# A change to a kernel

A Trainium2 kernel in raw Bass. Each change is traced through the code before it is run; then its result is given, and at the end why.

## The inputs

From the reference program:

~~~python
kernel_name = 'mk_sandwich_d1_jaxref_r8_91a45b'
~~~

The reference program's inputs, by name, type and shape:

~~~text
L0_attn_hidden_states: float32 [4, 512, 512]
L0_attn_q_codes: int32 [512, 4096]
L0_attn_q_scales: float32 [4, 4096]
L0_attn_k_codes: int32 [512, 1024]
L0_attn_k_scales: float32 [4, 1024]
L0_attn_v_codes: int32 [512, 1024]
L0_attn_v_scales: float32 [4, 1024]
L0_attn_o_codes: int32 [4096, 512]
L0_attn_o_scales: float32 [32, 512]
L0_ffn_gate_w: int32 [1376, 512]
L0_ffn_gate_s: float32 [1376]
L0_ffn_up_w: int32 [1376, 512]
L0_ffn_up_s: float32 [1376]
L0_ffn_down_w: int32 [512, 1376]
L0_ffn_down_s: float32 [512]
~~~

## The kernel

This version passes the check below. Parts that the changes do not touch are left out, as marked.

~~~python
from contextlib import ExitStack
import concourse.bass as bass
from concourse import mybir
F32 = mybir.dt.float32
F16 = mybir.dt.float16
I32 = mybir.dt.int32
ALU = mybir.AluOpType
ACT = mybir.ActivationFunctionType
AX = mybir.AxisListType.X
P = 128
NB, S, D = 4, 512, 512
NH, NKV, HD = 32, 8, 128
GS = 128
HG = NH // NKV
KT = D // P
TT = S // P
NT = NB * TT
UNITS = NKV * NB
QW, KW = HG * HD, HD
GW = QW + 2 * KW
DFF = 1376
FT = -(-DFF // P)
FLAST = DFF - (FT - 1) * P
EPS = 1e-5
X_UP = 16.0
W_UP = 1024.0
P_UP = 4096.0
O_UP = 16.0
H_DOWN = 1.0 / 16.0
QK_UP = 16.0
SCORE_SCALE = float(HD) ** -0.5 / (QK_UP * QK_UP)
MASKED = 32768.0
# ... lines 33 to 37 left out
PW = 1280
# ... lines 39 to 41 left out
START = ("K", "V", "Q0", "Q1", "Q2", "Q3")
def sequence(slots):
    return tuple(x for pieces in slots for x in ("O0", "O1", "O2") + pieces + ("O3",))
def made(U, r, h, slots, back=0):
# ... lines 46 to 48 left out
    for piece in slots[h - back]:
        if piece[0] in "KVQ":
            at = names.index(piece)
            upto = [name for name in names[:at + 1] if name[0] in "KVQ"]
            result.append((U + 1, 1 - r, piece, at % 2, pieces_before(U) + len(upto),
                           act_before(U) + sum(map(act_takes, upto))))
    return result
def pieces_before(U):
    return len(START) * (U + 1)
def outs_before(U):
    return 16 * U - 4
def act_takes(piece):
    return 1 if piece == "V" else 2
def act_before(U):
    return 11 * (U + 1)
def rope_index(V, piece):
    return 5 * V + (0 if piece == "K" else 1 + int(piece[1]))
def after(eng, sem, value):
    if isinstance(value, int) and value <= 0:
        return
# ... lines 69 to 75 stand in the diff
        def sem(name):
            return ctx.enter_context(nc.semaphore(name))
        def psum(name, shape):
            return ctx.enter_context(nc.psum_tensor(name, shape, F32))
        def sb(name, shape, dt, where=ctx):
            return where.enter_context(nc.sbuf_tensor(name, shape, dt))
        ps_s = psum("ps_s", [P, 3, 512])
        ps_o = psum("ps_o", [P, 512])
        ps_t = psum("ps_t", [P, 2, 512])
# ... lines 85 to 89 left out
        ffn_w = sb("ffn_w", [P, 2 * KT * DFF + FT * D], F16)
        gate_w = ffn_w[:, 0:KT * DFF].rearrange("p (k f) -> p k f", k=KT)
        up_w = ffn_w[:, KT * DFF:2 * KT * DFF].rearrange("p (k f) -> p k f", k=KT)
        down_w = ffn_w[:, 2 * KT * DFF:].rearrange("p (k d) -> p k d", k=FT)
        xs = ffn_w[:, 0:2 * NT * D].bitcast(F32).rearrange("p (t d) -> p t d", d=D)
        gate_f = sb("gate_f", [P, FT], F32)
        up_f = sb("up_f", [P, FT], F32)
        down_f = sb("down_f", [P, D], F32)
        ident = sb("ident", [P, P], F32)
        stats = sb("stats", [P, 4, 6], F32)
        mv = sb("mv", [P, 4, 2], F32)
        ve = sb("ve", [P, 4], F32)
        rstd = sb("rstd", [P, 4], F32)
# ... lines 103 to 107 left out
        w_hi = sb("w_hi", [P, 2 * KT, GW], F16, att)
        w_lo = sb("w_lo", [P, 2 * KT, GW], F16, att)
        wo = sb("wo", [P, 2 * HG, D], F16, att)
        wo_scale = sb("wo_scale", [P, NH, KT], F32, att)
        w_code = sb("w_code", [P, 2, GW], I32, att)
        w_scale = sb("w_scale", [P, 2, GW], F32, att)
        o_code = sb("o_code", [P, 2, D], I32, att)
        w_val = sb("w_val", [P, GW], F32, att)
# ... lines 116 to 121 left out
        prob = sb("prob", [P, 2, PW], F32, att)
# ... lines 123 to 128 left out
        mask_f = sb("mask_f", [P, P], F32, att)
        big_id = sb("big_id", [P, P], F16, att)
        mask = sb("mask", [P, P], F16, att)
        neg_max = sb("neg_max", [P, 2, TT], F32, att)
        exp_bias = sb("exp_bias", [P, 2, TT], F32, att)
        exp_sum = sb("exp_sum", [P, 2, TT], F32, att)
        inv_sum = sb("inv_sum", [P, 2, TT], F32, att)
        att.close()
        silu = sb("silu", [P, 2, S], F32)
        hid = sb("hid", [P, 2, S], F32)
        h_hi = sb("h_hi", [P, FT, S], F16)
# ... lines 140 to 145 stand in the diff
        o_in = [sem("o_in0"), sem("o_in1")]
        ffn_in = sem("ffn_in")
        sc_in = sem("sc_in")
        res_in = [sem("res_in0"), sem("res_in1")]
        out_dma = [sem(f"out_dma{i}") for i in range(TT)]
        pool_passed = sem("pool_passed")
        sp_passed = sem("sp_passed")
        half_set = sem("half_set")
        y_zero = sem("y_zero")
        sc_cv = sem("sc_cv")
        mask_set = sem("mask_set")
# ... lines 157 to 162 stand in the diff
        xt_lo = sem("xt_lo")
        w_cent = sem("w_cent")
        w_prod = sem("w_prod")
        w_hid = sem("w_hid")
        w_lod = sem("w_lod")
        o_cent = sem("o_cent")
        piece_ps = sem("piece_ps")
        piece_act = sem("piece_act")
# ... lines 171 to 181 left out
        t_ps = sem("t_ps")
# ... lines 183 to 197 left out
        m_xhi = sem("m_xhi")
        m_xlo = sem("m_xlo")
        g_ps = sem("g_ps")
        u_ps = sem("u_ps")
        silu_done = sem("silu_done")
        hid_done = sem("hid_done")
        h_hid = sem("h_hid")
        h_lod = sem("h_lod")
# ... lines 206 to 211 stand in the diff
            def load_x(b):
                sp.dma_start(xs[:, b * TT:(b + 1) * TT, :],
                             x[b].rearrange("(t p) d -> p t d", p=P)).then_inc(x_in[b], 16)
            def load_w(n, buf):
# ... lines 216 to 242 stand in the diff
            for m in range(2):
                load_o(m, m)
            load_w(4, 0)
# ... lines 246 to 256 stand in the diff
                load_o(U + 5, (r + 1) % 2)
            with sp.Fori(0, UNITS // 2 - 1) as p:
                for r in range(2):
                    unit(2 * p + r, r)
            def load_res(t):
                after(sp, m_res, t - 1)
                sp.dma_start(xres[:, t % 2, :], x[t // TT, (t % TT) * P:(t % TT + 1) * P, :]).then_inc(res_in[t % 2], 16)
            sp.wait_ge(rot_sum, 5 * UNITS)
            for t in range(TT):
                load_res(t)
            for c in range(NB):
# ... lines 268 to 270 left out
                for i in range(TT):
                    t = c * TT + i
                    sp.wait_ge(out_rdy, t + 1)
                    sp.dma_start(out[t // TT, (t % TT) * P:(t % TT + 1) * P, :], z[:, i, :]).then_inc(out_dma[i], 16)
            for i in range(TT):
                sp.wait_ge(out_dma[i], 16 * NB)
        @block.gpsimd
        def _(pool):
            pool.memset(minus_half[:, :], -0.5).then_inc(half_set, 1)
            pool.wait_ge(half_set, 1)
# ... lines 281 to 288 stand in the diff
                pool.wait_ge(w_cent, n - KT + 1)
                pool.tensor_tensor(w_val[:, :], w_val[:, :], w_scale[:, buf, :], ALU.mult).then_inc(w_prod, 1)
            def rotate(V, vpar, piece, acted, taken):
                buf = rope_index(vpar, piece) % 2
                pool.wait_ge(piece_act, acted)
                pool.tensor_tensor(swap[:, buf, :], swap[:, buf, :], sin[:, :], ALU.mult).then_inc(sin_done, 1)
                pool.wait_ge(piece_dve, taken)
                pool.wait_ge(sin_done, rope_index(V, piece) + 1)
                pool.tensor_tensor(rot[:, buf, :], rot[:, buf, :], swap[:, buf, :], ALU.add).then_inc(rot_sum, 1)
            def normalise(n, hp):
                pool.wait_ge(inv_done, n + 1)
                pool.sem_inc(pool_passed)
                for group in GROUPS:
                    for i in group:
                        a = P_AT[i]
                        t = prob[:, hp, a:a + (i + 1) * P]
                        pool.tensor_scalar(t, t, inv_sum[:, hp, i:i + 1], P_UP, ALU.mult, ALU.mult).then_inc(norm_done, 1)
# ... lines 306 to 326 stand in the diff
            full = (FT - 1) * P
            pool.dma_start(down_w[:, 0:FT - 1, :], down_t[0:full, :].rearrange("(k p) f -> p k f", p=P)).then_inc(ffn_in, 16)
            pool.dma_start(down_w[0:FLAST, FT - 1, :], down_t[full:DFF, :]).then_inc(ffn_in, 16)
            def power(q):
                pool.wait_ge(m_ve, q + 1)
                pool.tensor_tensor(rstd[:, q % 4:q % 4 + 1], ve[:, q % 4:q % 4 + 1], minus_half[:, 0:1],
                                   ALU.pow).then_inc(m_rstd, 1)
            def unit(U, r, slots, last=False, first=False):
                for h in range(HG):
                    if not (first and h == 0):
# ... lines 337 to 339 left out
                    if not (last and h == HG - 1):
                        normalise(U * HG + h + 1, (h + 1) % 2)
# ... lines 342 to 347 left out
            unit(0, 0, FULL, first=True)
            unit(1, 1, FULL)
            with pool.Fori(1, UNITS // 2 - 1) as p:
                for r in range(2):
                    unit(2 * p + r, r, FULL)
            unit(UNITS - 2, 0, FULL)
            unit(UNITS - 1, 1, LAST, last=True)
            for q in range(2 * TT, 3 * NT):
                power(q)
        @block.scalar
# ... lines 358 to 364 stand in the diff
                act.activation(flat(wo[:, bass.ds(m & (2 * HG - 1), 1), :]), o_code[:, buf, :], ACT.Copy,
                               bias=-8.0).then_inc(o_cent, 1)
            def xt_high(b):
                for t in range(b * TT, (b + 1) * TT):
                    act.wait_ge(xt_ps, t + 1)
                    act.activation(x_hi[:, :, t * P:(t + 1) * P],
                                   ps_t[:, t % 2, :].rearrange("p (k c) -> p k c", k=KT),
                                   ACT.Copy, scale=X_UP).then_inc(xt_hi, 1)
            def rope_high(V, vpar, piece):
                buf = rope_index(vpar, piece) % 2
                if piece == "K":
                    dst = k_hi[:, vpar, :]
                    after(act, s_ps, (V - 1) * HG * NG)
                else:
                    dst = q_hi[:, int(piece[1]), :]
                    after(act, s_ps, ((V - 1) * HG + int(piece[1]) + 1) * NG)
                act.wait_ge(rot_sum, rope_index(V, piece) + 1)
                act.activation(dst, rot[:, buf, :], ACT.Copy).then_inc(rot_hi, 1)
            def take(V, vpar, piece, bank, n):
                act.wait_ge(piece_ps, n + 1)
                if piece == "V":
                    after(act, ot_ps, (V - 1) * HG)
                    act.activation(v_hi[:, vpar, :], ps_p[:, bank, :], ACT.Copy,
                                   scale=1.0 / (X_UP * W_UP)).then_inc(piece_act, 1)
                else:
                    buf = rope_index(vpar, piece) % 2
                    after(act, rot_sum, rope_index(V, piece) - 1)
                    act.activation(swap[0:64, buf, :], ps_p[64:128, bank, :], ACT.Copy).then_inc(piece_act, 1)
                    act.activation(swap[64:128, buf, :], ps_p[0:64, bank, :], ACT.Copy).then_inc(piece_act, 1)
            def start_piece(j):
                take(0, 0, START[j], j % 2, j)
                if j and START[j - 1] != "V":
                    rope_high(0, 0, START[j - 1])
            def exps(n, hp):
                act.wait_ge(bias_done, n + 1)
                after(act, t_ps, (n - 1) * NG)
                for group in GROUPS:
                    for i in group:
                        bank, col = S_AT[i]
                        w = (i + 1) * P
                        act.activation(prob[:, hp, P_AT[i]:P_AT[i] + w], ps_s[:, bank, col:col + w], ACT.Exp,
                                       bias=exp_bias[:, hp, i:i + 1], scale=SCORE_SCALE,
                                       accum_out=exp_sum[:, hp, i:i + 1]).then_inc(exp_done, 1)
            def pt_high(n, g):
                act.wait_ge(t_ps, n * NG + g + 1)
                after(act, ot_ps, n)
                for i in GROUPS[g]:
                    bank, col = T_AT[i]
                    act.activation(pt_hi[:, 0:i + 1, i * P:(i + 1) * P],
                                   ps_t[:, bank, col:col + (i + 1) * P].rearrange("p (j c) -> p j c", j=i + 1),
                                   ACT.Copy).then_inc(pt_hid, 1)
            def ot_high(n, hp):
                act.wait_ge(ot_ps, n + 1)
                after(act, o_ps, (n - 1) * KT)
                act.activation(ot_hi[:, hp, :], ps_o[:, :], ACT.Copy, scale=O_UP / P_UP).then_inc(ot_hid, 1)
            def xn_high(t, bank):
# ... lines 421 to 454 stand in the diff
                    if h == 3 and not last:
                        after(act, o_ps, outs_before(U) + 4)
                        o_centre(U + 4, r % 2)
                    pt_high(n, 0)
                    if h == 2 and not last:
                        act.wait_ge(piece_ps, pieces_before(U))
                        w_high(U + 5)
                    pt_high(n, 1)
                    pt_high(n, 2)
                    if not (first and h == 0):
# ... lines 465 to 467 left out
                    if not (last and h == HG - 1):
                        exps(n + 1, (h + 1) % 2)
                    for V, vpar, piece, bank, taken, acted in made(U, r, h, slots):
                        take(V, vpar, piece, bank, taken - 1)
                    for piece in slots[h]:
                        if piece[0] == "X":
                            xn_high(int(piece[1]), ps_p[:, sequence(slots).index(piece) % 2, :])
                    ot_high(n, h % 2)
            unit(0, 0, FULL, first=True)
            unit(1, 1, FULL)
# ... lines 478 to 487 stand in the diff
                act.wait_ge(hid_done, j + 1)
                after(act, d_ps, c * TT)
                act.activation(h_hi[0:rows, f, :], hid[0:rows, j % 2, :], ACT.Copy).then_inc(h_hid, 1)
            for c in range(NB):
                for f in range(FT):
                    j = c * FT + f
                    rows = P if f < FT - 1 else FLAST
                    if c + 1 < NB and f in (4, 6, 8, 10):
                        xn_high((c + 1) * TT + (f - 4) // 2, ps_t[:, 1, :])
                    act.wait_ge(g_ps, j + 1)
                    after(act, hid_done, j - 1)
                    act.activation(silu[0:rows, j % 2, :], gu_bank[2 * (j % 2)][0:rows, :], ACT.Silu,
                                   scale=gate_f[0:rows, f:f + 1]).then_inc(silu_done, 1)
                    if f:
                        hidden_high(c, f - 1)
                hidden_high(c, FT - 1)
        @block.tensor
        def _(pe):
# ... lines 506 to 512 stand in the diff
                    mm.then_inc(xt_ps, 1)
            def project(V, piece, bank):
                a = QW if piece == "K" else int(piece[1]) * HD
                w0 = ((V >> 2) & 1) * KT
                x0 = (V & (NB - 1)) * S
                for k in range(KT):
                    wh, wl = flat(w_hi[:, bass.ds(w0 + k, 1), a:a + HD]), flat(w_lo[:, bass.ds(w0 + k, 1), a:a + HD])
                    xh, xl = x_hi[:, k, bass.ds(x0, S)], x_lo[:, k, bass.ds(x0, S)]
# ... lines 521 to 524 left out
            def project_v(V, bank):
                w0 = ((V >> 2) & 1) * KT
                x0 = (V & (NB - 1)) * S
                a = QW + KW
                for i in range(TT):
                    o = ps_p[:, bank, i * HD:(i + 1) * HD]
                    for k in range(KT):
                        wh, wl = flat(w_hi[:, bass.ds(w0 + k, 1), a:a + HD]), flat(w_lo[:, bass.ds(w0 + k, 1), a:a + HD])
                        xh, xl = x_hi[:, k, bass.ds(x0 + i * P, P)], x_lo[:, k, bass.ds(x0 + i * P, P)]
# ... lines 534 to 537 left out
            def output(U, h, hp, nt, bank):
                w = flat(wo[:, bass.ds(((U >> 2) & 1) * HG + h, 1), nt * P:(nt + 1) * P])
                pe.matmul(ps_p[:, bank, :], w, ot_hi[:, hp, :], start=True, stop=False)
                pe.matmul(ps_p[:, bank, :], w, ot_lo[:, hp, :], start=False, stop=True).then_inc(o_ps, 1)
            def scores(n, U, upar, h, g):
                if g == 0:
                    pe.wait_ge(rot_lo, rope_index(U, f"Q{h}") + 1)
                    after(pe, exp_done, n * TT)
                for i in GROUPS[g]:
# ... lines 547 to 553 left out
                    mm = pe.matmul(ps_s[:, bank, col + i * P:col + w], big_id[:, :], mask[:, :],
                                   start=False, stop=True)
                mm.then_inc(s_ps, 1)
            def transposes(n, hp, g):
                pe.wait_ge(norm_done, n * TT + DONE[g])
                after(pe, pt_lod, n * TT + DONE[0] if g == 2 else n * TT)
                for i in GROUPS[g]:
                    bank, col = T_AT[i]
                    for j in range(i + 1):
                        mm = pe.transpose(ps_t[:, bank, col + j * P:col + (j + 1) * P],
                                          prob[:, hp, P_AT[i] + j * P:P_AT[i] + (j + 1) * P], ident[:, :])
                mm.then_inc(t_ps, 1)
            def attend(n, U, upar):
                pe.wait_ge(pt_lod, (n + 1) * TT)
                pe.wait_ge(piece_dve, pieces_before(U - 1) + 2)
                after(pe, ot_lod, n)
# ... lines 570 to 576 left out
            def turn_y(t, bank):
                for k in range(KT):
                    mm = pe.transpose(bank[:, k * P:(k + 1) * P],
                                      y[:, t // TT, k, (t % TT) * P:(t % TT + 1) * P], ident[:, :])
                mm.then_inc(y_ps, 1)
            def turn_xn(t, bank):
                pe.wait_ge(m_xn, t + 1)
                for k in range(KT):
                    mm = pe.transpose(bank[:, k * P:(k + 1) * P], xn[:, t % 2, k * P:(k + 1) * P], ident[:, :])
                mm.then_inc(m_xt, 1)
            def start_piece(j):
                after(pe, piece_dve, j - 1)
                if j == 0:
# ... lines 590 to 607 stand in the diff
                def bank_free():
                    if first and idx < 6:
                        return
                    ahead = (sequence(FULL)[-2:] + names)[idx]
                    if idx < 2:
                        outs, pieces = outs_before(U), pieces_before(U)
                    else:
                        outs = outs_before(U) + sum(q[0] == "O" for q in names[:idx - 1])
                        pieces = pieces_before(U) + sum(q[0] in "KVQ" for q in names[:idx - 1])
                    if ahead[0] == "O":
                        after(pe, o_add, outs)
# ... lines 619 to 624 left out
                def out_tile(n, h, nt):
                    nonlocal idx
                    if not (first and h == 0):
# ... lines 628 to 630 left out
                            output(U - 1, HG - 1, 1, nt, idx % 2)
                        else:
                            pe.wait_ge(o_cent, U + 4)
                            output(U, h - 1, (h - 1) % 2, nt, idx % 2)
                    idx += 1
                for h in range(HG):
                    n = U * HG + h
                    more = not (last and h == HG - 1)
                    nxt = (n + 1, U, r, h + 1) if h < HG - 1 else (n + 1, U + 1, (r + 1) % 2, 0)
                    if more:
                        scores(*nxt, 0)
                    transposes(n, h % 2, 0)
                    transposes(n, h % 2, 1)
                    if more:
                        scores(*nxt, 1)
                    out_tile(n, h, 0)
                    out_tile(n, h, 1)
                    if more:
                        scores(*nxt, 2)
                    transposes(n, h % 2, 2)
                    out_tile(n, h, 2)
                    for piece in slots[h]:
# ... lines 653 to 658 left out
                        else:
                            pe.wait_ge(w_lod, U + 5)
# ... lines 661 to 664 left out
            unit(0, 0, FULL, first=True)
# ... lines 666 to 679 left out
            for c in range(NB):
                for f in range(FT):
                    j = c * FT + f
                    rows = P if f < FT - 1 else FLAST
# ... lines 684 to 695 left out
                    after(pe, silu_done, j - 1)
                    after(pe, hid_done, j - 1)
                    for w, bank, done in ((gate_w, 2 * (j % 2), g_ps), (up_w, 2 * (j % 2) + 1, u_ps)):
# ... lines 699 to 704 left out
                for i in range(TT):
                    t = c * TT + i
                    after(pe, z_done, t - 1)
                    if t < 2:
                        pe.wait_ge(o_add, outs)
                    for f in range(FT):
                        rows = P if f < FT - 1 else FLAST
                        w = down_w[0:rows, f, :]
                        if i == 0:
                            pe.wait_ge(h_lod, c * FT + f + 1)
                        pe.matmul(ps_p[:, t % 2, :], h_hi[0:rows, f, i * P:(i + 1) * P], w, start=(f == 0), stop=False)
                        mm = pe.matmul(ps_p[:, t % 2, :], h_lo[0:rows, f, i * P:(i + 1) * P], w,
                                       start=False, stop=(f == FT - 1))
                    mm.then_inc(d_ps, 1)
        @block.vector
        def _(dve):
# ... lines 721 to 748 stand in the diff
                    dve.scalar_tensor_tensor(x_lo[:, :, t * P:(t + 1) * P],
                                             ps_t[:, t % 2, :].rearrange("p (k c) -> p k c", k=KT), X_UP,
                                             x_hi[:, :, t * P:(t + 1) * P], ALU.mult, ALU.subtract).then_inc(xt_lo, 1)
            def take(V, vpar, piece, bank, acted):
                dve.wait_ge(piece_act, acted)
                if piece == "V":
                    dve.scalar_tensor_tensor(v_lo[:, vpar, :], ps_p[:, bank, :], 1.0 / (X_UP * W_UP),
                                             v_hi[:, vpar, :], ALU.mult, ALU.subtract).then_inc(piece_dve, 1)
                else:
                    buf = rope_index(vpar, piece) % 2
                    after(dve, rot_lo, rope_index(V, piece) - 1)
                    dve.tensor_tensor(rot[:, buf, :], ps_p[:, bank, :], cos[:, :], ALU.mult).then_inc(piece_dve, 1)
            def rope_low(V, vpar, piece):
                buf = rope_index(vpar, piece) % 2
                hi, lo = (k_hi[:, vpar, :], k_lo[:, vpar, :]) if piece == "K" else \
                    (q_hi[:, int(piece[1]), :], q_lo[:, int(piece[1]), :])
                dve.wait_ge(rot_hi, rope_index(V, piece) + 1)
                dve.tensor_tensor(lo, rot[:, buf, :], hi, ALU.subtract).then_inc(rot_lo, 1)
            def start_piece(j):
                if j == 0:
                    dve.wait_ge(table_in, 64)
                take(0, 0, START[j], j % 2, sum(map(act_takes, START[:j + 1])))
                if j and START[j - 1] != "V":
                    rope_low(0, 0, START[j - 1])
            def add_output(U, h, nt, bank, n):
                dve.wait_ge(o_ps, n + 1)
                tile = flat(y[:, bass.ds(U & (NB - 1), 1), nt, :])
                scale = wo_scale[:, bass.ds(((U >> 2) & (NKV - 1)) * HG + h, 1), nt]
                dve.scalar_tensor_tensor(tile, ps_p[:, bank, :], scale, tile, ALU.mult, ALU.add).then_inc(o_add, 1)
# ... lines 778 to 783 left out
            def bias(n, hp):
                dve.wait_ge(max_done, (n + 1) * TT)
                after(dve, exp_done, (n - 1) * TT)
                dve.tensor_scalar(exp_bias[:, hp, :], neg_max[:, hp, :], SCORE_SCALE, None, ALU.mult).then_inc(bias_done, 1)
# ... lines 788 to 790 left out
            def pt_low(n, g):
                dve.wait_ge(pt_hid, n * TT + DONE[g])
                for i in GROUPS[g]:
                    bank, col = T_AT[i]
                    dve.tensor_tensor(pt_lo[:, 0:i + 1, i * P:(i + 1) * P],
                                      ps_t[:, bank, col:col + (i + 1) * P].rearrange("p (j c) -> p j c", j=i + 1),
                                      pt_hi[:, 0:i + 1, i * P:(i + 1) * P], ALU.subtract).then_inc(pt_lod, 1)
            def ot_low(n, hp):
                dve.wait_ge(ot_hid, n + 1)
# ... lines 800 to 832 stand in the diff
            step, asked = [0], [0]
            def link(ins):
                step[0] += 1
                ins.then_inc(m_step, 1)
                dve.wait_ge(m_step, step[0])
            def statistics(source):
                q = asked[0] % 4
                asked[0] += 1
                link(dve.bn_stats(stats[:, q, :], source))
                link(dve.bn_aggr(mv[:, q, :], stats[:, q, :]))
                dve.tensor_scalar(ve[:, q:q + 1], mv[:, q, 1:2], EPS, None, ALU.add).then_inc(m_ve, 1)
# ... lines 844 to 846 left out
            def into_rows(t, bank):
# ... lines 848 to 850 left out
                dve.tensor_scalar(rows_of(t), bank.rearrange("p (k c) -> p k c", k=KT), mv[:, q, 0:1],
                                  rstd[:, q:q + 1], ALU.subtract, ALU.mult).then_inc(y_read, 1)
# ... lines 853 to 858 left out
            def to_xn(t, q):
                dve.wait_ge(m_rstd, asked[0])
                after(dve, m_xt, t - 1)
                dve.tensor_scalar(xn[:, t % 2, :].rearrange("p (k c) -> p k c", k=KT), rows_of(t), mv[:, q, 0:1],
                                  rstd[:, q:q + 1], ALU.subtract, ALU.mult).then_inc(m_xn, 1)
            def xn_low(t, bank):
                dve.wait_ge(m_xhi, t + 1)
                dve.scalar_tensor_tensor(x_lo[:, :, t * P:(t + 1) * P], bank.rearrange("p (k c) -> p k c", k=KT), X_UP,
                                         x_hi[:, :, t * P:(t + 1) * P], ALU.mult, ALU.subtract).then_inc(m_xlo, 1)
            def unit(U, r, slots, last=False, first=False):
                names = sequence(slots)
                def out_tile(h, nt):
                    at = [i for i, name in enumerate(names) if name == f"O{nt}"][h]
                    before = outs_before(U) + h * KT + nt
                    if h:
                        add_output(U, h - 1, nt, at % 2, before)
                    elif not first:
                        add_output(U - 1, HG - 1, nt, at % 2, before)
                for h in range(HG):
# ... lines 878 to 894 left out
                    if not (first and h == 0):
                        for V, vpar, piece, bank, taken, acted in made(U, r, h, slots, 1):
                            if piece != "V":
                                rope_low(V, vpar, piece)
                    if more:
                        invert(n + 1, hp)
                    if h == 3 and not last:
                        w_low(U + 5)
# ... lines 903 to 916 left out
            unit(0, 0, FULL, first=True)
# ... lines 918 to 921 left out
            unit(UNITS - 2, 0, FULL)
            unit(UNITS - 1, 1, LAST, last=True)
            for nt in range(KT):
                add_output(UNITS - 1, HG - 1, nt, nt % 2, 4 * UNITS * HG - 4 + nt)
            def hidden_low(c, f):
                j = c * FT + f
                rows = P if f < FT - 1 else FLAST
                dve.wait_ge(h_hid, j + 1)
# ... lines 930 to 936 stand in the diff
                link(dve.tensor_scalar(z[:, i, :], z[:, i, :], mv[:, q, 0:1], rstd[:, q:q + 1],
                                       ALU.subtract, ALU.mult))
                zi = z[:, i, :].rearrange("p (k c) -> p k c", k=KT)
                dve.tensor_tensor(zi, zi, rows_of(t), ALU.add).then_inc(out_rdy, 1)
            for c in range(NB):
                for f in range(FT):
                    j = c * FT + f
                    rows = P if f < FT - 1 else FLAST
# ... lines 945 to 948 left out
                    after(dve, h_lod, j - 1)
                    dve.scalar_tensor_tensor(hid[0:rows, j % 2, :], gu_bank[2 * (j % 2) + 1][0:rows, :],
                                             up_f[0:rows, f:f + 1], silu[0:rows, j % 2, :],
                                             ALU.mult, ALU.mult).then_inc(hid_done, 1)
# ... lines 953 to 958 left out
                hidden_low(c, FT - 1)
                for i in range(TT):
                    t = c * TT + i
                    dve.wait_ge(d_ps, t + 1)
                    after(dve, out_dma[i], 16 * c)
                    dve.tensor_tensor(z[:, i, :], ps_p[:, t % 2, :], down_f[:, :], ALU.mult).then_inc(z_done, 1)
                    dve.wait_ge(z_done, t + 1)
                    finish(t, statistics(z[:, i, :]))
def rope_tables():
    import numpy as np
    f32 = np.float32
    inv = f32(1.0) / f32(10000.0) ** (np.arange(0, HD, 2, dtype=f32) / f32(HD))
    angle = np.arange(S, dtype=f32)[:, None] * inv[None, :]
    up = f32(QK_UP / (X_UP * W_UP))
    cos, sin = np.cos(angle).T * up, np.sin(angle).T * up
    return np.concatenate([cos, cos]).astype(f32), np.concatenate([-sin, sin]).astype(f32)
def halves(a):
# ... lines 976 to 981 stand in the diff
    from concourse.bass_utils import run_bass_kernel_spmd
    given = {k.replace("L0_", "").replace("attn_", "").replace("ffn_", ""): np.asarray(v) for k, v in inputs.items()}
# ... lines 984 to 996 stand in the diff
    }
    arrays = {k: np.ascontiguousarray(v) for k, v in arrays.items()}
    nc = bacc.Bacc("TRN2", target_bir_lowering=False, num_devices=1)
    args = [nc.dram_tensor(k, v.shape, mybir.dt.from_np(v.dtype), kind="ExternalInput").ap() for k, v in arrays.items()]
    out = nc.dram_tensor("out", (NB, S, D), F32, kind="ExternalOutput").ap()
    layer(nc, *args, out)
    return run_bass_kernel_spmd(nc, [arrays], core_ids=[0]).results[0]["out"]
~~~

## The check

Each version is built for the chip and then run in the instruction-level simulator with its race detector on. The run must end, and the outputs must be finite and agree with the reference within bounds. A version can fail by a data race, a semaphore race, a deadlock, NaN or inf, wrong values, a read of memory that it has not written, or a refusal by the build. The simulator fills memory that was never written with NaN and refuses most reads of bytes that still belong to an earlier tile.

## Change 1, to the kernel above

~~~diff
--- before.py
+++ after.py
@@ -69,7 +69,7 @@
     eng.wait_ge(sem, value)
 def flat(ap):
     return ap.rearrange("p a w -> p (a w)")
-def layer(nc, x, q_codes, q_scales, k_codes, k_scales, v_codes, v_scales, o_codes, o_scales,
+def layer(nc, x, w_codes, w_scales, o_codes, o_scales,
           gate_t, gate_s, up_t, up_s, down_t, down_s, cos_t, sin_t, ident_in, mask_in, out):
     ctx = ExitStack()
     with ctx:
@@ -140,6 +140,7 @@
         h_lo = sb("h_lo", [P, FT, S], F16)
         z = sb("z", [P, TT, D], F32)
         x_in = [sem(f"x_in{b}") for b in range(NB)]
+        x0_in = [sem(f"x0_in{i}") for i in range(TT)]
         const_in = sem("const_in")
         table_in = sem("table_in")
         w_in = [sem("w_in0"), sem("w_in1")]
@@ -157,6 +158,7 @@
         ln_stat = sem("ln_stat")
         ln_ve = sem("ln_ve")
         ln_rstd = sem("ln_rstd")
+        ln_first = sem("ln_first")
         ln_done = sem("ln_done")
         xt_ps = sem("xt_ps")
         xt_hi = sem("xt_hi")
@@ -206,6 +208,8 @@
         d_ps = sem("d_ps")
         z_done = sem("z_done")
         out_rdy = sem("out_rdy")
+        def w_product(n):
+            return prob[:, n % 2, 0:GW] if isinstance(n, int) and n < KT else w_val[:, :]
         block = ctx.enter_context(nc.Block())
         @block.sync
         def _(sp):
@@ -216,27 +220,27 @@
                 after(sp, w_prod, n - 1)
                 sp.sem_inc(sp_passed)
                 G, k = (n >> 2) & (NKV - 1), n & (KT - 1)
-                for codes, scales, at, width in ((q_codes, q_scales, 0, QW), (k_codes, k_scales, QW, KW),
-                                                 (v_codes, v_scales, QW + KW, KW)):
-                    sp.dma_start(w_code[:, buf, at:at + width],
-                                 codes[bass.ds(k * P, P), bass.ds(G * width, width)]).then_inc(w_in[buf], 16)
-                    sp.dma_start(w_scale[:, buf, at:at + width],
-                                 scales[bass.ds(k, 1), bass.ds(G * width, width)].to_broadcast([P, width])
-                                 ).then_inc(w_in[buf], 16)
+                sp.dma_start(w_code[:, buf, :],
+                             w_codes[bass.ds(G, 1), bass.ds(k * P, P), :].rearrange("a p w -> p (a w)")
+                             ).then_inc(w_in[buf], 16)
+                sp.dma_start(w_scale[:, buf, :],
+                             w_scales[bass.ds(G, 1), bass.ds(k, 1), :].rearrange("a k w -> (a k) w").to_broadcast([P, GW])
+                             ).then_inc(w_in[buf], 16)
             def load_o(m, buf):
                 after(sp, o_cent, m - 1)
                 sp.sem_inc(sp_passed)
                 H = m & (NH - 1)
                 sp.dma_start(o_code[:, buf, :], o_codes[bass.ds(H * P, P), :]).then_inc(o_in[buf], 16)
-            load_x(0)
+            for i in range(TT):
+                sp.dma_start(xs[:, i, :], x[0, i * P:(i + 1) * P, :]).then_inc(x0_in[i], 16)
             load_w(0, 0)
             sp.dma_start(ident[:, :], ident_in).then_inc(const_in, 16)
             load_w(1, 1)
+            load_w(2, 0)
+            load_w(3, 1)
             load_x(1)
             for t, src in ((cos, cos_t), (sin, sin_t), (mask_f, mask_in)):
                 sp.dma_start(t[:, :], src).then_inc(table_in, 16)
-            load_w(2, 0)
-            load_w(3, 1)
             load_x(2)
             load_x(3)
             sp.dma_start(wo_scale[:, :, :], o_scales).then_inc(table_in, 16)
@@ -246,11 +250,8 @@
             load_w(5, 1)
             for m in range(2, 5):
                 load_o(m, m % 2)
-            full = (FT - 1) * P
-            with nc.allow_non_contiguous_dma(reason="one scale of a partition each, 1376 of them"):
-                for t, src in ((gate_f, gate_s), (up_f, up_s)):
-                    sp.dma_start(t[:, 0:FT - 1], src[0:full].rearrange("(k p) -> p k", p=P)).then_inc(sc_in, 16)
-                    sp.dma_start(t[0:FLAST, FT - 1:FT], src[full:DFF].rearrange("(p a) -> p a", a=1)).then_inc(sc_in, 16)
+            for t, src in ((gate_f, gate_s), (up_f, up_s)):
+                sp.dma_start(t[:, :], src).then_inc(sc_in, 16)
             sp.dma_start(down_f[:, :], down_s.rearrange("(a d) -> a d", a=1).to_broadcast([P, D])).then_inc(sc_in, 16)
             def unit(U, r):
                 load_w(U + 6, r % 2)
@@ -281,8 +282,15 @@
             def rstd_batch(b):
                 pool.wait_ge(ln_ve, b + 1)
                 pool.tensor_tensor(rstd[:, :], ve[:, :], minus_half[:, :], ALU.pow).then_inc(ln_rstd, 1)
+            def norm_rows(b):
+                rstd_batch(b)
+                pool.wait_ge(ln_rstd, b + 1)
+                for i in range(TT):
+                    t = b * TT + i
+                    pool.tensor_scalar(xs[:, t, :], xs[:, t, :], mv[:, i, 0:1], rstd[:, i:i + 1],
+                                       ALU.subtract, ALU.mult).then_inc(ln_done, 1)
             def dequant_w(n, buf):
-                pool.wait_ge(w_in[buf], 96 * ((n >> 1) + 1))
+                pool.wait_ge(w_in[buf], 32 * ((n >> 1) + 1))
                 after(pool, w_lod, n)
                 pool.sem_inc(pool_passed)
                 pool.tensor_scalar(w_val[:, :], w_code[:, buf, :], -8.0, 1.0, ALU.add, ALU.mult).then_inc(w_cent, 1)
@@ -306,21 +314,21 @@
             def start_piece(j):
                 if START[j] != "V":
                     rotate(0, 0, START[j], sum(map(act_takes, START[:j + 1])), j + 1)
-            rstd_batch(0)
             for b in range(NB):
                 pool.memset(y[:, b, :, :], 0.0).then_inc(y_zero, 1)
-            rstd_batch(1)
+            rstd_batch(0)
+            norm_rows(1)
             pool.wait_ge(table_in, 64)
             start_piece(0)
             start_piece(1)
-            rstd_batch(2)
+            norm_rows(2)
             start_piece(2)
             start_piece(3)
-            rstd_batch(3)
+            norm_rows(3)
             start_piece(4)
+            normalise(0, 0)
             start_piece(5)
             dequant_w(4, 0)
-            normalise(0, 0)
             pool.wait_ge(xt_lo, NT)
             pool.dma_start(gate_w[:, :, :], gate_t.rearrange("(k p) f -> p k f", p=P)).then_inc(ffn_in, 16)
             pool.dma_start(up_w[:, :, :], up_t.rearrange("(k p) f -> p k f", p=P)).then_inc(ffn_in, 16)
@@ -358,7 +366,7 @@
         def _(act):
             def w_high(n):
                 act.wait_ge(w_prod, n + 1)
-                act.activation(flat(w_hi[:, bass.ds(n & (2 * KT - 1), 1), :]), w_val[:, :], ACT.Copy,
+                act.activation(flat(w_hi[:, bass.ds(n & (2 * KT - 1), 1), :]), w_product(n), ACT.Copy,
                                scale=W_UP).then_inc(w_hid, 1)
             def o_centre(m, buf):
                 act.wait_ge(o_in[buf], 16 * ((m >> 1) + 1))
@@ -421,34 +429,34 @@
                 act.wait_ge(m_xt, t + 1)
                 act.activation(x_hi[:, :, t * P:(t + 1) * P], bank.rearrange("p (k c) -> p k c", k=KT),
                                ACT.Copy, scale=X_UP).then_inc(m_xhi, 1)
+            act.wait_ge(const_in, 16)
+            act.activation(big_id[:, :], ident[:, :], ACT.Copy, scale=MASKED).then_inc(mask_set, 1)
+            w_high(0)
             xt_high(0)
-            for n in range(KT):
+            for n in range(1, KT):
                 w_high(n)
-            xt_high(1)
             start_piece(0)
             start_piece(1)
-            xt_high(2)
+            xt_high(1)
             start_piece(2)
             start_piece(3)
+            xt_high(2)
+            act.wait_ge(table_in, 64)
+            act.activation(mask[:, :], mask_f[:, :], ACT.Copy, scale=-MASKED).then_inc(mask_set, 1)
+            start_piece(4)
+            exps(0, 0)
+            start_piece(5)
             xt_high(3)
-            start_piece(4)
-            start_piece(5)
             rope_high(0, 0, START[-1])
-            act.wait_ge(table_in, 64)
-            act.wait_ge(const_in, 16)
-            act.activation(big_id[:, :], ident[:, :], ACT.Copy, scale=MASKED).then_inc(mask_set, 1)
-            act.activation(mask[:, :], mask_f[:, :], ACT.Copy, scale=-MASKED).then_inc(mask_set, 1)
             act.mul(wo_scale[:, :, :], wo_scale[:, :, :], 1.0 / O_UP).then_inc(sc_cv, 1)
-            exps(0, 0)
             w_high(4)
             for m in range(4):
                 o_centre(m, m % 2)
-            act.wait_ge(sc_in, 80)
-            act.mul(gate_f[:, 0:FT - 1], gate_f[:, 0:FT - 1], 1.0 / X_UP).then_inc(sc_cv, 1)
-            act.mul(gate_f[0:FLAST, FT - 1:FT], gate_f[0:FLAST, FT - 1:FT], 1.0 / X_UP).then_inc(sc_cv, 1)
-            act.mul(up_f[:, 0:FT - 1], up_f[:, 0:FT - 1], H_DOWN / X_UP).then_inc(sc_cv, 1)
-            act.mul(up_f[0:FLAST, FT - 1:FT], up_f[0:FLAST, FT - 1:FT], H_DOWN / X_UP).then_inc(sc_cv, 1)
-            act.mul(down_f[:, :], down_f[:, :], 1.0 / H_DOWN).then_inc(sc_cv, 1)
+            def ffn_scales():
+                act.wait_ge(sc_in, 48)
+                act.mul(gate_f[:, :], gate_f[:, :], 1.0 / X_UP).then_inc(sc_cv, 1)
+                act.mul(up_f[:, :], up_f[:, :], H_DOWN / X_UP).then_inc(sc_cv, 1)
+                act.mul(down_f[:, :], down_f[:, :], 1.0 / H_DOWN).then_inc(sc_cv, 1)
             def unit(U, r, slots, last=False, first=False):
                 for h in range(HG):
                     n = U * HG + h
@@ -478,10 +486,11 @@
             with act.Fori(1, UNITS // 2 - 1) as p:
                 for r in range(2):
                     unit(2 * p + r, r, FULL)
+            ffn_scales()
             unit(UNITS - 2, 0, FULL)
             unit(UNITS - 1, 1, LAST, last=True)
             xn_high(TT - 1, ps_t[:, 1, :])
-            act.wait_ge(sc_cv, 6)
+            act.wait_ge(sc_cv, 4)
             def hidden_high(c, f):
                 j = c * FT + f
                 rows = P if f < FT - 1 else FLAST
@@ -506,7 +515,7 @@
             pe.wait_ge(const_in, 16)
             def xt(b):
                 for t in range(b * TT, (b + 1) * TT):
-                    pe.wait_ge(ln_done, t + 1)
+                    pe.wait_ge(ln_first, t + 1) if b == 0 else pe.wait_ge(ln_done, t - TT + 1)
                     after(pe, xt_lo, t - 1)
                     for k in range(KT):
                         mm = pe.transpose(ps_t[:, t % 2, k * P:(k + 1) * P], xs[:, t, k * P:(k + 1) * P], ident[:, :])
@@ -590,18 +599,18 @@
                     pe.wait_ge(w_lod, KT)
                 (project_v(0, j % 2) if START[j] == "V" else project(0, START[j], j % 2))
             xt(0)
-            xt(1)
             start_piece(0)
             start_piece(1)
-            xt(2)
+            xt(1)
             start_piece(2)
             start_piece(3)
-            xt(3)
+            xt(2)
             start_piece(4)
-            start_piece(5)
             pe.wait_ge(mask_set, 2)
             for g in range(NG):
                 scores(0, 0, 0, 0, g)
+            start_piece(5)
+            xt(3)
             def unit(U, r, slots, last=False, first=False):
                 names = sequence(slots)
                 idx = 0
@@ -721,28 +730,28 @@
             def w_low(n):
                 dve.wait_ge(w_hid, n + 1)
                 at = bass.ds(n & (2 * KT - 1), 1)
-                dve.scalar_tensor_tensor(flat(w_lo[:, at, :]), w_val[:, :], W_UP, flat(w_hi[:, at, :]),
+                dve.scalar_tensor_tensor(flat(w_lo[:, at, :]), w_product(n), W_UP, flat(w_hi[:, at, :]),
                                          ALU.mult, ALU.subtract).then_inc(w_lod, 1)
             def dequant(n):
-                dve.wait_ge(w_in[n % 2], 96 * (n // 2 + 1))
-                after(dve, w_lod, n)
-                dve.scalar_tensor_tensor(w_val[:, :], w_code[:, n % 2, :], -8.0, w_scale[:, n % 2, :],
+                dve.wait_ge(w_in[n % 2], 32 * (n // 2 + 1))
+                after(dve, w_lod, n - 1)
+                dve.scalar_tensor_tensor(w_product(n), w_code[:, n % 2, :], -8.0, w_scale[:, n % 2, :],
                                          ALU.add, ALU.mult).then_inc(w_prod, 1)
             def norm_stats(b):
-                dve.wait_ge(x_in[b], 16)
                 for i in range(TT):
+                    dve.wait_ge(x_in[b], 16) if b else dve.wait_ge(x0_in[i], 16)
                     dve.bn_stats(stats[:, i, :], xs[:, b * TT + i, :]).then_inc(ln_stat, 1)
                 for i in range(TT):
                     dve.wait_ge(ln_stat, 2 * TT * b + TT)
+                    after(dve, ln_done, (b - 1) * TT)
                     dve.bn_aggr(mv[:, i, :], stats[:, i, :]).then_inc(ln_stat, 1)
                 dve.wait_ge(ln_stat, 2 * TT * (b + 1))
                 dve.tensor_scalar(ve[:, :], mv[:, :, 1], EPS, None, ALU.add).then_inc(ln_ve, 1)
-            def norm_rows(b):
-                dve.wait_ge(ln_rstd, b + 1)
+            def norm_first():
+                dve.wait_ge(ln_rstd, 1)
                 for i in range(TT):
-                    t = b * TT + i
-                    dve.tensor_scalar(xs[:, t, :], xs[:, t, :], mv[:, i, 0:1], rstd[:, i:i + 1],
-                                      ALU.subtract, ALU.mult).then_inc(ln_done, 1)
+                    dve.tensor_scalar(xs[:, i, :], xs[:, i, :], mv[:, i, 0:1], rstd[:, i:i + 1],
+                                      ALU.subtract, ALU.mult).then_inc(ln_first, 1)
             def xt_low(b):
                 for t in range(b * TT, (b + 1) * TT):
                     dve.wait_ge(xt_hi, t + 1)
@@ -800,33 +809,33 @@
                 dve.scalar_tensor_tensor(ot_lo[:, hp, :], ps_o[:, :], O_UP / P_UP, ot_hi[:, hp, :],
                                          ALU.mult, ALU.subtract).then_inc(ot_lod, 1)
             norm_stats(0)
-            norm_rows(0)
             dequant(0)
+            norm_first()
+            dequant(1)
+            w_low(0)
             xt_low(0)
-            w_low(0)
-            for n in range(1, KT):
-                dequant(n)
-                w_low(n)
+            dequant(2)
+            w_low(1)
+            dequant(3)
+            w_low(2)
+            w_low(3)
             norm_stats(1)
-            norm_rows(1)
-            xt_low(1)
             start_piece(0)
             start_piece(1)
+            xt_low(1)
             norm_stats(2)
-            norm_rows(2)
-            xt_low(2)
             start_piece(2)
             start_piece(3)
+            xt_low(2)
             norm_stats(3)
-            norm_rows(3)
-            xt_low(3)
             start_piece(4)
-            start_piece(5)
-            rope_low(0, 0, START[-1])
             for g in range(NG):
                 maxima(0, 0, g)
             bias(0, 0)
+            start_piece(5)
             invert(0, 0)
+            xt_low(3)
+            rope_low(0, 0, START[-1])
             w_low(4)
             dve.wait_ge(y_zero, NB)
             dve.wait_ge(sc_cv, 1)
@@ -930,7 +939,7 @@
                 dve.tensor_tensor(h_lo[0:rows, f, :], hid[0:rows, j % 2, :], h_hi[0:rows, f, :],
                                   ALU.subtract).then_inc(h_lod, 1)
             xn_low(TT - 1, ps_t[:, 1, :])
-            dve.wait_ge(sc_cv, 6)
+            dve.wait_ge(sc_cv, 4)
             def finish(t, q):
                 i = t % TT
                 dve.wait_ge(m_rstd, asked[0])
@@ -976,6 +985,12 @@
     import numpy as np
     r, c = a.shape
     return np.ascontiguousarray(a.reshape(r, c // HD, HD // 2, 2).transpose(0, 1, 3, 2).reshape(r, c))
+def by_group(*arrays):
+    import numpy as np
+    return np.concatenate([a.reshape(a.shape[0], NKV, -1).transpose(1, 0, 2) for a in arrays], axis=2)
+def by_partition(scales):
+    import numpy as np
+    return np.pad(scales, (0, FT * P - DFF)).reshape(FT, P).T
 def kernel(**inputs):
     import numpy as np
     import concourse.bacc as bacc
@@ -984,13 +999,12 @@
     cos, sin = rope_tables()
     arrays = {
         "x": given["hidden_states"],
-        "q_codes": halves(given["q_codes"]), "q_scales": halves(given["q_scales"]),
-        "k_codes": halves(given["k_codes"]), "k_scales": halves(given["k_scales"]),
-        "v_codes": given["v_codes"], "v_scales": given["v_scales"],
+        "w_codes": by_group(halves(given["q_codes"]), halves(given["k_codes"]), given["v_codes"]),
+        "w_scales": by_group(halves(given["q_scales"]), halves(given["k_scales"]), given["v_scales"]),
         "o_codes": given["o_codes"],
         "o_scales": given["o_scales"].reshape(NH, KT, P).transpose(2, 0, 1),
-        "gate_t": given["gate_w"].T, "gate_s": given["gate_s"],
-        "up_t": given["up_w"].T, "up_s": given["up_s"],
+        "gate_t": given["gate_w"].T, "gate_s": by_partition(given["gate_s"]),
+        "up_t": given["up_w"].T, "up_s": by_partition(given["up_s"]),
         "down_t": given["down_w"].T, "down_s": given["down_s"],
         "cos_t": cos, "sin_t": sin,
         "ident_in": np.eye(P, dtype=np.float32), "mask_in": np.triu(np.ones((P, P), np.float32), 1),
~~~

### Trace

1. Hunks in order.
- Signature: q/k/v codes and scales merge into `w_codes`, `w_scales`.
- New semaphores `x0_in[0..3]` and `ln_first`. `w_product(n)` gives `prob[:, n % 2, 0:GW]` for n<4, else `w_val`.
- SP: two DMAs per `load_w`; batch 0 of x in four DMAs; `load_w(2)`, `load_w(3)` earlier; gate and up scales one DMA each.
- Pool: `norm_rows(1..3)` on `xs`, count 32 for 96, memsets first, `normalise(0, 0)` before `start_piece(5)`.
- ACT: `w_product` in `w_high`; start-up reordered, `exps(0, 0)` early, `xt_high(3)` late; `ffn_scales()` after the loop; `sc_cv` 6 becomes 4.
- PE: `xt` waits on `ln_first` or `ln_done`; `xt(3)` moves after the first scores and `start_piece(5)`.
- DVE: `w_product`, new waits, `norm_first`, `xt_low(3)` after `invert(0, 0)`.
- Host: `by_group`, `by_partition`.

2. Loads. `w_in[buf]` now gets 2×16 = 32 per load, and both `dequant` and `dequant_w` wait 32 times the load number. `load_w(2, 0)` waits `w_prod` ≥ 1, so the wait for 32 has already passed when more increments start. `load_w(3, 1)` waits `w_prod` ≥ 2, that is `dequant(1)`, which needs `norm_first` and therefore `x0_in`, all issued earlier on SP. No cycle arises. The width is GW = 512 + 256 = 768, and `by_group` gives 512+128+128 columns per group, in the order `project` and `project_v` read them.

3. Does `w_product` clash in `prob`? GW 768 fits PW 1280. `dequant(2)` rewrites slot 0 after `w_lod` ≥ 1, and `w_low(0)` itself waited `w_hid` ≥ 1, so ACT and DVE have both read it. `dequant(3)` waits `w_lod` ≥ 2, with `w_low(1)` in front of it. `exps(0, 0)` overwrites slot 0 after `bias_done` ≥ 1, which DVE raises after `w_low(3)`. From n = 4 every user takes `w_val`, written first by Pool behind `w_lod` ≥ 4. Sound.

4. Layer-norm state. For b=1, `mv` is rewritten by DVE after `norm_first`, behind its wait for `ln_stat` ≥ 12, and `ve` after `ln_rstd` ≥ 1. For b=2, `bn_aggr` waits `ln_done` ≥ 4, and for b=3 it waits 8, so Pool has finished with `mv`, `rstd` and `ve`. Pool overwrites `rstd` for b=1 after `ln_ve` ≥ 2, which follows `norm_first`. PE waits `ln_done` ≥ t-3: 1 at t=4, 12 at t=15, matching twelve Pool increments. The Pool operands are all in SBUF, as the Trainium skill's PSUM page demands of GpSimd.

5. Is there a circular wait around piece 5? Pool has `normalise(0, 0)` before rotating Q3, and it needs `invert`, which DVE issues after `start_piece(5)`. DVE there does the Q3 product and `rope_low` of Q2, which needs `rot_hi` ≥ 4 and so `rot_sum` ≥ 4; Pool gave that in `start_piece(4)`. ACT's Q3 take needs `rot_sum` ≥ 3. ACT's `exps(0, 0)` needs scores that PE issues before piece 5. The chain advances.

6. Scales. `sc_in` gets 3×16 = 48. `sc_cv` gets 1 + 3 = 4. `by_partition` pads 1376 to 1408 and yields [128, 11], the shape of `gate_f`. `table_in` still totals 64, and SP reaches all four DMAs without waiting on ACT.

7. Does `start_piece(0)` on PE have its x? Its wait is `w_lod` ≥ KT. `w_low(3)` follows `xt_low(0)` on DVE, and `xt_low(0)` waited on `xt_hi`. This holds.

8. Who frees `ps_t` after the moved `xt(3)`? It writes t=12..15 to banks 0, 1, 0, 1 under `after(pe, xt_lo, t - 1)`. At t=14 PE needs 13, at t=15 it needs 14. So once the last transposes are issued, the reads of t=14 (bank 0) and t=15 (bank 1) by `xt_high(3)` on ACT and `xt_low(3)` on DVE can be outstanding.

9. The next PE work is `unit(0, 0, FULL, first=True)`. At h=0 it issues `scores(*nxt, 0)` with n=1: waits `rot_lo` ≥ 3 and `exp_done` ≥ 4. Both come from work that ACT and DVE do before xt(3). These matmuls go to `ps_s`. Then `transposes(0, 0, 0)` waits `norm_done` ≥ DONE[0], while `after(pe, pt_lod, 0)` emits nothing since the value is 0. It writes `ps_t[:, bank, ...]`.

10. Does `norm_done` cover the old reads? Its chain is `normalise(0, 0)` ← `inv_done` ≥ 1 ← `invert(0, 0)` on DVE. Before the change, `xt_low(3)` preceded `invert` on DVE, so the chain closed it. Now the list reads `invert(0, 0)`, `xt_low(3)`, `rope_low(...)`. On ACT, `exps(0, 0)` also precedes `xt_high(3)`. The chain therefore says nothing about `xt_hi` or `xt_lo` reaching 16.

11. Could another PE wait close it? `bank_free` returns for idx < 6 when `first`, and concerns `ps_p`. Pool's `xt_lo` ≥ 16 wait comes after `normalise(0, 0)`, so it does not hold `norm_done` back. Lines 547 to 553 inside `scores` are left out, but they belong to matmuls into `ps_s`; nothing printed there names `xt_lo`. `T_AT` is unseen, yet `ps_t` has only two banks and neither is protected: t=14 sits in bank 0 and t=15 in bank 1, so whichever bank group 0 uses is exposed. Both groups 0 and 1 are issued before any wait on `pt_lod`.

12. Consequence: PE writes `ps_t` while ACT or DVE may still read xᵀ of rows 14 and 15. The Trainium skill's PSUM page also makes an overlapping TensorE write and a ScalarE or VectorE read in one bank and quadrant a collision error. The values of `x_hi`, `x_lo` for batch 3 could be damaged too, but the unordered access comes first.

13. Weighing. Loads, weight products, layer-norm buffers and scale counts hold, and no deadlock is seen. The one fault is the missing order between `xt_low(3)`/`xt_high(3)` reads and the first attention transposes into `ps_t`. The missing edge exists on every schedule, so the race detector is expected to report it.

Verdict before the run: it fails with a data race (chance of passing: 6 in 100).

### Result

The version failed with a data race.

~~~text
PsumBankConflict: PSUM bank conflict (core 0): Activation READ(ps_t) and the earlier PE WRITE(ps_t) both use PSUM bank 4, partitions 0-31, and nothing orders them: the earlier instruction is PE instruction #196 and engine Activation is only synchronized with PE instructions through #184.
Prior Instruction I-2382 :  PE Matmult out=[dt.float32@ps_t_set+384:[[1024, 128], [1, 128]]] in=[dt.float32@ident_set:[[128, 128], [1, 128]], dt.float32@prob_set+384:[[2560, 128], [1, 128]]] start_tensor_calc=True stop_tensor_calc=True is_transpose=True tile_size=(128, 128) tile_position=(0, 0)  update:S[t_ps]++1
Current Instruction I-932 : ACT Activation wait:S[xt_ps]>=15 out=[dt.float16@x_hi_set+1792:[[8192, 128], [2048, 4], [1, 128]]] in=[dt.float32@ps_t_set:[[1024, 128], [1, 512]], 0, 16, 0] func=ActivationFunctionType.Copy  update:S[xt_hi]++1
~~~

## Trying a fix

Step 10 found this: I-2382 (PE #196) transposes `prob` into `ps_t` bank 0, the message's bank 4, and nothing orders it after I-932, `xt_high(3)` at t=14 behind `xt_ps` ≥ 15, which reads it. PE must wait for `xt_lo` ≥ `NT` after `xt(3)`; that covers both readers and both banks.

~~~diff
--- before.py
+++ after.py
@@ -612,4 +612,5 @@
             start_piece(5)
             xt(3)
+            pe.wait_ge(xt_lo, NT)
             def unit(U, r, slots, last=False, first=False):
                 names = sequence(slots)
~~~

The sixteenth `xt_lo` follows every DVE read and, through `xt_hi`, every ACT read of `ps_t`. No circular wait shows: the first scores and piece 5 are issued before the new wait, and `xt_low(3)` needs nothing PE issues later. Sixteen is the final count. The remaining risk is a second fault in the reordered start-up, or in left-out lines that use `pool_passed` or `sp_passed`. Chance of passing: 84 in 100.

The patched version passed the check.

The run confirms that the new wait removes the reported conflict and that no second fault shows in the check; the patched version was not run on a chip. The patch cures the fault but adds slightly more order than needed: it also holds `scores(*nxt, 0)`, which writes `ps_s`, so those matmuls lose their overlap with the last readers. Placed directly before `transposes(n, h % 2, 0)`, under `first and h == 0`, the wait would leave them free.

## Why change 1 failed

The rule that decides is in the Trainium skill's PSUM page: accesses by two engines to one bank and quadrant must be ordered, whichever bytes they touch. In the passing kernel DVE ran `xt_low(3)`, itself behind `xt_hi`, before `invert(0, 0)`, so `norm_done` covered both readers. If the accesses overlap, a chip raises `PSUM_COLLISION`; if PE writes first, `x_hi` and `x_lo` of batch 3 take attention data.

The trace in hindsight. Steps 8 to 11 decided it, and they hold. Step 10 named the protection that was removed. The result settles step 11's doubt about the unseen `T_AT`: a transpose of `prob` does land in bank 0 of `ps_t`. Step 11 rested partly on the left-out lines 547 to 553 in `scores`; the message confirms that nothing there orders the pair. The recounts agree: `xt_lo` 13 and 14 at t = 14 and 15, `rot_lo` 3, `exp_done` 4, `ln_done` 1 to 12, `sc_in` 48, `sc_cv` 4. The patched version's pass agrees with the finding that this missing order was the one fault.

To carry over. When start-up work that shares a PSUM tensor with the main loop is moved later, check that the loop's first write still waits for the moved readers, above all where a guard such as `after(..., 0)` emits nothing on the first trip.
